# A change to a kernel

A Trainium2 kernel in raw Bass. Each change is traced through the code before it is run; then its result is given, and at the end why.

## The inputs

From the reference program:

~~~python
kernel_name = 'mk_audio_tower_d1_tok_aud1d512_r4_f5ffe8'
~~~

The reference program's inputs, by name, type and shape:

~~~text
x: float32 [64, 4000]
L0_attn_W_in: float32 [644, 128]
L0_attn_conv_w: float32 [384, 1, 4]
L0_attn_conv_b: float32 [384]
L0_attn_dt_bias: float32 [4]
L0_attn_A_log: float32 [4]
L0_attn_D: float32 [4]
L0_attn_norm_w: float32 [256]
L0_attn_W_out: float32 [128, 256]
L0_ffn_gate_w: float32 [128, 16]
L0_ffn_w1: float32 [16, 128, 512]
L0_ffn_b1: float32 [16, 512]
L0_ffn_w2: float32 [16, 512, 128]
L0_ffn_b2: float32 [16, 128]
L0_ffn_sw1: float32 [128, 512]
L0_ffn_sb1: float32 [512]
L0_ffn_sw2: float32 [512, 128]
L0_ffn_sb2: float32 [128]
~~~

## The kernel

This version passes the check below. Parts that the changes do not touch are left out, as marked.

~~~python
from contextlib import ExitStack
import numpy as np
import concourse.bass as bass
from concourse import mybir
F32 = mybir.dt.float32
F16 = mybir.dt.float16
BF16 = mybir.dt.bfloat16
I32 = mybir.dt.int32
U32 = mybir.dt.uint32
ALU = mybir.AluOpType
ACT = mybir.ActivationFunctionType
AX = mybir.AxisListType
B, S = 64, 33
HOP = 128
NBLK = S + 1
TOK = 3 * S
T = -(-B // 3)
PAIRS = T // 2
BANKS = -(-T // 4)
PAIR = 2 * TOK
NTOK = B * S
D, DIN, NST, NH, HD = 128, 256, 64, 4, 64
E, HID, HC = 16, 512, 4
CAP = NTOK // E
EPS = 1e-5
MAIN = 128
LEFT = CAP - MAIN
NL = E * LEFT
SLOTB = 16
SLOTA = -(-CAP // SLOTB)
ROW = D + E
GROUPS = 3
# ... lines 33 to 37 left out
XCUT = ((0, 2), (2, 6), (6, 12), (12, 17), (17, 22))
NORM1 = ((0, 8), (8, 16), (16, T))
N1_V = ((0, 2), (8, 10, 12), (16, 17, 18, 19, 20, 21))
# ... lines 41 to 50 stand in the diff
SEGC = 15
SEGS = -(-T * NH // SEGC)
WORK = 7500
HALF = E // 2
AHEAD = 10
JOINED = 8
TILES = ((0, 12), (12, T))
def program(nc, a):
    ctx = ExitStack()
    with ctx:
        def sb(name, shape, dt=F32):
            return ctx.enter_context(nc.sbuf_tensor(name, shape, dt))
        def sem(name):
            return ctx.enter_context(nc.semaphore(name))
        xT = sb("xT", [128, 2, T * TOK])
        wtok = sb("wtok", [128, D + 1])
# ... lines 67 to 73 stand in the diff
        dt_bias, a_log = rows[:, 0:NH], rows[:, NH:2 * NH]
        tri = sb("tri", [TOK, TOK])
        seg = sb("seg", [TOK, TOK + S])
        later, upto = seg[:, 0:TOK], seg[:, TOK:TOK + S]
        ident = sb("ident", [128, 128])
        ones = sb("ones", [128, GROUPS * TOK])
        gate_w = sb("gate_w", [128, E])
# ... lines 81 to 100 left out
        earlier = const(NL)
        own_e = const(E)
        invalid = const(1)
# ... lines 104 to 113 stand in the diff
        nmean, rstd, s_sum, s_dif, s_sq, s_var, shift = (small[:, n, :] for n in range(7))
        zero = sb("zero", [128, D])
        half_neg = sb("half_neg", [TOK, T])
        share = sb("share", [128, 1])
        eps2 = sb("eps2", [TOK, 2])
        dtw = sb("dtw", [TOK, 6, T * NH])
        dt_x, dt_abs, dt_exp, dt_log, dt, decay = (dtw[:, n, :] for n in range(6))
        rms = sb("rms", [TOK, 2, T])
# ... lines 122 to 145 left out
        yg = carve(128, 2, 2, PAIR)
        ysq2 = carve(128, 2, PAIR)
        ysq = carve(128, PAIR)
        ysq_last = carve(128, 2, PAIR)
# ... lines 150 to 157 left out
        stage = carve(TOK, 2, 2, D)
        xe = xT[:, 0, 0:E * CAP].rearrange("p (e c) -> p e c", e=E)
        ye = uT[:, 0:E * CAP].rearrange("p (e c) -> p e c", e=E)
        mx = sb("mx", [TOK, T])
        den = sb("den", [TOK, T])
        rden = sb("rden", [TOK, T])
        ex = sb("ex", [TOK, T, E])
# ... lines 165 to 207 left out
        ps = ctx.enter_context(nc.psum_tensor("ps", [128, 8, 512], F32))
        psf = ps[:, :, :].rearrange("p b n -> p (b n)")
        x_ld = {c: sem(f"x_ld{c}") for c, _ in XCUT}
        ld = {n: sem("ld_" + n) for n in (
# ... lines 212 to 214 left out
        var_ok, pow_ok, u_ok, uT_mm, uT_sb = sem("var_ok"), sem("pow_ok"), sem("u_ok"), sem("uT_mm"), sem("uT_sb")
        dt_mm, dtx_ok, log_ok, dec_ok, spread_ok, seg_mm, seg_ok, lm_ok = (sem(n) for n in (
            "dt_mm", "dtx_ok", "log_ok", "dec_ok", "spread_ok", "seg_mm", "seg_ok", "lm_ok"))
        v_step, a_step, p_step = sem("v_step"), sem("a_step"), sem("p_step")
        ua_ok, up_ok, u2a_ok, u2p_ok, shift_ok, mean_ok = (sem(n) for n in (
            "ua_ok", "up_ok", "u2a_ok", "u2p_ok", "shift_ok", "mean_ok"))
        prep_v, prep_p, exp_a_ok = sem("prep_v"), sem("prep_p"), sem("exp_a_ok")
        x_mm, bc_mm, z_mm, y_mm, xtr_mm, g_mm, o_mm = (sem(n) for n in (
            "x_mm", "bc_mm", "z_mm", "y_mm", "xtr_mm", "g_mm", "o_mm"))
        taps, gtri_ok, sq_ok, xrow_ok, o_sb = (sem(n) for n in (
            "taps", "gtri_ok", "sq_ok", "xrow_ok", "o_sb"))
        bc_ok, yg_ok, xs_ok, zs_ok, gm_ok, ysq_ok = (sem(n) for n in (
            "bc_ok", "yg_ok", "xs_ok", "zs_ok", "gm_ok", "ysq_ok"))
        conv_ok, tap1_zero, bc_zero, ysq_last_ok = (sem(n) for n in ("conv_ok", "tap1_zero", "bc_zero", "ysq_last_ok"))
        tap_v, tap0_ok, ms_ok, rms_ok = (sem(n) for n in ("tap_v", "tap0_ok", "ms_ok", "rms_ok"))
        h2_ok, st2_ok, u2_ok, u2T_mm, u2T_sb, hb_ok = (sem(n) for n in (
            "h2_ok", "st2_ok", "u2_ok", "u2T_mm", "u2T_sb", "hb_ok"))
        lg_mm, sm_v, sm_a, prob_ok, pT_mm, pT_sb, tab_st = (sem(n) for n in (
            "lg_mm", "sm_v", "sm_a", "prob_ok", "pT_mm", "pT_sb", "tab_st"))
        cmp_ok, sign_ok, even_ok, cnt_mm, srch_v, l1_mm, hid_ok, l2_mm, stg_ok = (sem(n) for n in (
# ... lines 235 to 240 stand in the diff
        zero_ok, odd_st, rank_ok = (sem(n) for n in ("zero_ok", "odd_st", "rank_ok"))
        added, joined = [sem("added0"), sem("added1")], sem("joined")
        hot_a = sem("hot_a")
        dg_ok, idx_mm, idx_ok, dgl_ok = sem("dg_ok"), sem("idx_mm"), sem("idx_ok"), sem("dgl_ok")
        left_idx_ok = sem("left_idx_ok")
        got_ld = [sem(f"got_ld{n}") for n in range(E + 1)]
        xe_mm, xe_sb, e1_mm, e1_ok, e2_mm, ye_ok, yt_mm, ys_ok = (sem(n) for n in (
            "xe_mm", "xe_sb", "e1_mm", "e1_ok", "e2_mm", "ye_ok", "yt_mm", "ys_ok"))
        yel_ok, left_ok, left_mm, dup_ok = sem("yel_ok"), sem("left_ok"), sem("left_mm"), sem("dup_ok")
# ... lines 250 to 253 left out
        def tile_of(ap, t, n=1):
            return ap[:, bass.ds(t * TOK, n * TOK)]
# ... lines 256 to 265 left out
        def seg_part(c):
            return slice(c * SEGC, min((c + 1) * SEGC, T * NH))
        def seg_bank(c):
            return ps[0:TOK, (7, 4, 5)[c % 3], 0:S * (min((c + 1) * SEGC, T * NH) - c * SEGC)]
        def first_pair(i):
# ... lines 271 to 276 stand in the diff
            return psf[0:TOK, bass.ds(t * 128, n * 128)]
        XA, XB, BC = ps[:, 0, 0:PAIR], ps[:, 0, PAIR:2 * PAIR], ps[:, 1, 0:PAIR]
        Z = ps[:, 2, 0:2 * PAIR]
# ... lines 280 to 293 stand in the diff
                if isinstance(name, int):
                    sp.dma_start(dst, a["xT"][:, :, name * TOK:key * TOK]).then_inc(x_ld[name], 16)
                    continue
                sp.dma_start(dst, a[name]).then_inc(ld[key], 16)
            sp.wait_ge(zero_ok, 1)
            sp.dma_start(odd_dram.rearrange("(p r) c -> p r c", r=B // 2),
# ... lines 300 to 305 stand in the diff
                sp.wait_ge(stg_ok, p - JOINED + 1)
                sp.dma_start(out[p * PAIR:(p + 1) * PAIR, :].rearrange("(j p) c -> p j c", p=TOK),
                             stage[:, p % 2, :, :]).then_inc(out_st[p % 2], 16)
            sp.wait_ge(stg_ok, PAIRS - JOINED)
            sp.dma_start(out[(PAIRS - 1) * PAIR:NTOK - S, :], stage[:, 0, 0, :]).then_inc(out_st[0], 16)
            sp.dma_start(out[NTOK - S:NTOK, :], stage[0:S, 0, 1, :]).then_inc(out_st[0], 16)
        @block.tensor
        def _(pe):
            def project(p):
                if pair(p) and pair(p - 1):
                    pe.wait_ge(taps, 3 * p)
                if pair(p):
                    pe.matmul(BC, w_in[:, 512:640], tile_of(uT, 2 * p, 2), start=True, stop=True).then_inc(bc_mm, 1)
                    for dst, c in ((XA, 256), (XB, 384)):
                        mm = pe.matmul(dst, w_in[:, c:c + 128], tile_of(uT, 2 * p, 2), start=True, stop=True)
                    mm.then_inc(x_mm, 1)
            def g_product(i, q):
# ... lines 323 to 325 left out
                for j in range(2):
                    mm = pe.matmul(G[:, j, :], bs_all[:, q, j * TOK:(j + 1) * TOK], cs_all[:, q, j * TOK:(j + 1) * TOK],
                                   start=True, stop=True)
                mm.then_inc(g_mm, 1)
            def turn_x(i, q):
                pe.wait_ge(xs_ok, i + 1)
                for j in range(2):
                    for c in range(2):
                        mm = pe.transpose(XR[:, j, c * 128:(c + 1) * 128], xs2[:, q, c, j * TOK:(j + 1) * TOK],
                                          ident[:, :])
                mm.then_inc(xtr_mm, 1)
            def gate(i):
                if pair(i - 1):
                    pe.wait_ge(zs_ok, i)
                for c in range(2):
                    mm = pe.matmul(Z[:, c * PAIR:(c + 1) * PAIR], w_in[:, c * 128:(c + 1) * 128],
                                   tile_of(uT, 2 * i, 2), start=True, stop=True)
                mm.then_inc(z_mm, 1)
            def block_mm(i, q):
# ... lines 345 to 352 left out
                if pair(i) and not ahead and not second_pair(i):
                    turn_x(i, q)
                    gate(i)
                if pair(i):
                    if pair(i - 1):
                        pe.wait_ge(yg_ok, i)
                    else:
                        pe.wait_ge(seg_ok, SEGS)
# ... lines 361 to 376 stand in the diff
                        if pair(i - 3):
# ... lines 378 to 386 stand in the diff
                    pe.wait_ge(gm_ok, i + 1)
                    pe.wait_ge(xrow_ok, i + 1)
                    for j in range(2):
                        for hh in range(NH):
                            mm = pe.matmul(Y[64 * (hh % 2):64 * (hh % 2) + 64, hh // 2, j * TOK:(j + 1) * TOK],
                                           xrow[:, j, hh * HD:(hh + 1) * HD], gm[:, j, hh, :], start=False, stop=(j == 1))
                    mm.then_inc(y_mm, 1)
# ... lines 394 to 405 left out
            def turn_tiles(k):
                t0, t1 = NORM1[k]
# ... lines 408 to 412 left out
            def dt_logits(k):
                for t in range(*NORM1[k]):
                    pe.wait_ge(uT_sb, t // 4 + 1)
                    mm = pe.matmul(ps[0:TOK, 6, t * NH:(t + 1) * NH], tile_of(uT, t), w_in[:, 640:644],
# ... lines 417 to 419 left out
            pe.wait_ge(ld["w_in"], 16)
            pe.wait_ge(uT_sb, 2)
            project(0)
            dt_logits(0)
            turn_tiles(1)
# ... lines 425 to 432 stand in the diff
                if c >= 3:
                    pe.wait_ge(seg_ok, c - 2)
                pe.matmul(seg_bank(c), later, spread[:, seg_part(c), :].rearrange("p t n -> p (t n)"),
# ... lines 436 to 447 stand in the diff
                mm.then_inc(l1_mm, 1)
            def l2(p, parts=(0, 1)):
                pe.wait_ge(hid_ok, p + 1)
                if p >= 2 + JOINED:
                    pe.wait_ge(stg_ok, p - 1 - JOINED)
                elif p >= 2:
                    pe.wait_ge(rows_ok, p - 1)
                for j in parts:
                    for c in range(HC):
                        mm = pe.matmul(ps[0:TOK, 4 + p % 2, j * D:(j + 1) * D], hid[:, p % 2, c, j * TOK:(j + 1) * TOK],
# ... lines 458 to 468 stand in the diff
                    elif t in N2_A:
# ... lines 470 to 499 stand in the diff
            for m in range(DIGITS):
# ... lines 501 to 506 stand in the diff
                    l1(m // 2 + 2)
            pe.wait_ge(tot_ok, 1)
# ... lines 509 to 512 left out
            for k in range(2):
                pe.wait_ge(pos_ok, k + 1)
                for g in range(GROUPS):
                    mm = pe.matmul(posT[:, g, :, :], pos[:, k, g, :], ident16[:, :].rearrange("p (j e) -> p j e", e=E),
                                   start=(k + g == 0), stop=(k == 1 and g == GROUPS - 1))
            mm.then_inc(posT_mm, 1)
            l1(10)
            l2(9)
            def list_part(k, n):
                pe.wait_ge(hot_ok, 2 * k + n + 1)
                es = slice(HALF * k, HALF * (k + 1))
                for t in range(*TILES[n]):
                    mm = pe.matmul(ps[:, 6 + k, 0:HALF * SLOTA], hotB[:, es, :, t].rearrange("p e n -> p (e n)"),
# ... lines 526 to 528 left out
            def index_column(k):
                pe.wait_ge(dg_ok, k + 1)
                pe.wait_ge(hid_ok, 10)
                for n in range(SLOTA - 1):
                    mm = pe.matmul(ps[:, 2 + k, 0:HALF], slide16[:, MAIN - SLOTB * n:2 * MAIN - SLOTB * n],
# ... lines 534 to 555 left out
            def first(e):
# ... lines 557 to 560 left out
            def layer1(e):
# ... lines 562 to 567 left out
                for c in range(HC):
                    mm = pe.matmul(ps[:, b + c // 2, (c % 2) * CAP:(c % 2 + 1) * CAP], w1[:, e, c * 128:(c + 1) * 128],
# ... lines 570 to 602 left out
        def _(act):
# ... lines 604 to 639 left out
            def block_act(i, q, part=None):
# ... lines 641 to 647 left out
                if pair(i - 1) and not last(i - 1):
# ... lines 649 to 651 left out
                    act.activation(ysq2[:, :, :], yg[:, 1 - q, :, :], ACT.Square).then_inc(sq_ok, 1)
                if part is not None:
# ... lines 654 to 666 stand in the diff
                act.wait_ge(h_sb, 2 * (k + 1))
                for t in N1_A[k]:
                    act.activation(u[:, t, 0:D], h[:, t, :], ACT.Identity, scale=rstd[:, t:t + 1],
                                   bias=shift[:, t:t + 1]).then_inc(ua_ok, 1)
            def keep_turned(g, turned, kept):
                n = min(4, T - 4 * g)
                act.wait_ge(turned, 4 * g + n)
                act.activation(tile_of(uT, 4 * g, n).rearrange("p (t c) -> p t c", t=n),
                               psf[:, g * 512:g * 512 + n * 128].rearrange("p (t c) -> p t c", t=n)[:, :, 0:TOK],
                               ACT.Copy).then_inc(kept, 1)
# ... lines 677 to 704 left out
            def norm2(tiles):
                for t in tiles:
                    act.wait_ge(shift_ok, 4 + sum(t >= t1 for _, t1 in NORM2))
                    act.activation(table[:, t, 0:D], h[:, t, :], ACT.Identity, scale=rstd[:, t:t + 1],
                                   bias=shift[:, t:t + 1]).then_inc(u2a_ok, 1)
            for i in range(3):
                block_act(i, i % 2)
            with act.Fori(0, (PAIRS - 4) // 2) as r:
                for q in range(2):
                    block_act(2 * r + (3 + q), (3 + q) % 2)
            block_act(PAIRS - 2, (PAIRS - 2) % 2)
# ... lines 716 to 733 stand in the diff
                q = p % 2
                for c in part:
                    g_ = act.activation(hid[:, q, c, :], ps[:, 2 * q + c // 2, (c % 2) * PAIR:(c % 2 + 1) * PAIR],
                                        ACT.Gelu_apprx_tanh, bias=sb1[:, c:c + 1])
                if HC - 1 in part:
                    g_.then_inc(hid_ok, 1)
            def copy_rows(p):
# ... lines 741 to 743 left out
                act.activation(stage[:, p % 2, :, :].rearrange("p j c -> p (j c)"), ps[0:TOK, 4 + p % 2, 0:2 * D],
                               ACT.Copy).then_inc(rows_ok, 1)
            act.activation(hid[:, 0, 0, 0:1], ident[:, 0:1], ACT.Gelu_apprx_tanh).then_inc(a_step, 1)
# ... lines 747 to 750 left out
            for m in range(DIGITS):
                act.wait_ge(srch_v, 4 * m + 1)
                with nc.allow_low_precision(reason="whole numbers up to 297"):
                    act.activation(signs, ge[:, :, :], ACT.Sign, bias=cand[:, 4:5].bitcast(F32),
# ... lines 755 to 760 stand in the diff
            gelu(9, (0, 1, 2, 3))
            gelu(10, (0, 1, 2, 3))
            act.wait_ge(l2_mm, PAIRS)
# ... lines 764 to 773 left out
        def _(pool):
# ... lines 775 to 783 left out
            def root(k, t0, t1):
                pool.wait_ge(var_ok, k)
                pool.tensor_tensor(rstd[:, t0:t1], s_var[:, t0:t1], half_neg[:, t0:t1], ALU.pow).then_inc(pow_ok, 1)
                pool.wait_ge(mean_ok, k)
                pool.wait_ge(pow_ok, k)
                pool.tensor_tensor(shift[:, t0:t1], nmean[:, t0:t1], rstd[:, t0:t1], ALU.mult).then_inc(shift_ok, 1)
            def norm2(tiles):
                for t in tiles:
                    pool.tensor_scalar(table[:, t, 0:D], h[:, t, :], nmean[:, t:t + 1], rstd[:, t:t + 1],
                                       ALU.add, ALU.mult).then_inc(u2p_ok, 1)
            def norm1(k):
                pool.wait_ge(h_sb, 2 * (k + 1))
                for t in N1_P[k]:
                    pool.tensor_scalar(u[:, t, 0:D], h[:, t, :], nmean[:, t:t + 1], rstd[:, t:t + 1],
                                       ALU.add, ALU.mult).then_inc(up_ok, 1)
            root(1, *NORM1[0])
            norm1(0)
            root(2, *NORM1[1])
            norm1(1)
            root(3, *NORM1[2])
# ... lines 804 to 810 stand in the diff
            wo.then_inc(prep_v, 1)
            def last_add(p, k):
                if pair(p):
                    cc = (slice(2, 3), slice(0, 2))[k]
# ... lines 815 to 817 left out
                    pool.tensor_tensor(conv[:, cc, :], taps3[:, cc, :], tap1[:, cc, :], ALU.add).then_inc(conv_ok, 1)
# ... lines 819 to 821 left out
            pool.wait_ge(ld["consts"], 16)
# ... lines 823 to 826 left out
            pool.tensor_scalar(iota_b[:, :, :], iota16[0:TOK, :].unsqueeze(2).broadcast_to([TOK, SLOTB, T]), -MID, None,
                               ALU.add).then_inc(prep_p, 1)
            pool.tensor_copy(slide16[:, :], slide).then_inc(prep_p, 1)
            pool.memset(ones16[:, :], 1.0).then_inc(prep_p, 1)
            pool.tensor_copy(ident16[:, :], ident[:, :]).then_inc(prep_p, 1)
            def scale_decays(p):
                if pair(p):
                    pool.wait_ge(seg_ok, min((8 * p + 7) // SEGC + 1, SEGS) if isinstance(p, int) else SEGS)
                    part = decays[:, bass.ds(2 * NH * p, 2 * NH), :]
                    pool.tensor_tensor(part, part, dt[:, bass.ds(2 * NH * p, 2 * NH)].unsqueeze(2)
                                       .broadcast_to([TOK, 2 * NH, S]), ALU.mult).then_inc(lm_ok, 1)
            def block_pool(i, q, part=None):
                scale_decays(i + 1)
# ... lines 840 to 846 stand in the diff
                last_add(i + 2, 0)
                if part is not None:
                    part()
                if pair(i - 1) and not last(i - 1):
                    pool.wait_ge(sq_ok, i)
                    if pair(i - 2):
                        pool.wait_ge(o_mm, i - 1)
                    pool.tensor_tensor(ysq[:, :], ysq2[:, 0, :], ysq2[:, 1, :], ALU.add).then_inc(ysq_ok, 1)
                last_add(i + 2, 1)
# ... lines 856 to 859 left out
            for i in range(3):
                block_pool(i, i % 2)
            with pool.Fori(0, (PAIRS - 4) // 2) as r:
                for q in range(2):
# ... lines 864 to 872 stand in the diff
            pool.wait_ge(base_st, 16)
            eleven = out[0:JOINED * PAIR, :].rearrange("(n r) c -> n (r c)", r=11)
# ... lines 875 to 891 stand in the diff
                pool.indirect_dma_start(got[:, e, :], None, table_dram, bass.IndirectOffsetOnAxis(idx[:, e:e + 1], 0))\
                    .then_inc(got_ld[e], 16)
# ... lines 894 to 901 left out
            for n in range(2):
                pool.wait_ge(acc_st[n], 16 * ((JOINED + 1 - n) // 2))
# ... lines 904 to 922 left out
        def _(dve):
            done = [0]
            def chain(ins):
                done[0] += 1
                ins.then_inc(v_step, 1)
                dve.wait_ge(v_step, done[0])
# ... lines 929 to 940 left out
            def block_dve(i, q, part=None):
                if pair(i):
                    dve.wait_ge(g_mm, i + 1)
                    dve.tensor_tensor(g_tri[:, :, :], G, tri[:, :].unsqueeze(1).broadcast_to([TOK, 2, TOK]), ALU.mult)\
                       .then_inc(gtri_ok, 1)
                if pair(i - 1):
                    dve.wait_ge(y_mm, i)
                    dve.wait_ge(zs_ok, i)
                    if pair(i - 3):
                        dve.wait_ge(o_mm, i - 2)
                    dve.tensor_tensor(yg[:, 1 - q, :, :], Y, zs[:, :, :], ALU.mult).then_inc(yg_ok, 1)
                    if last(i - 1):
                        dve.wait_ge(yg_ok, PAIRS)
                        dve.tensor_tensor(ysq_last[:, :, :], yg[:, 1 - q, :, :], yg[:, 1 - q, :, :], ALU.mult)\
                           .then_inc(ysq_last_ok, 1)
                if pair(i):
                    dve.wait_ge(lm_ok, i + 1)
                    dve.wait_ge(gtri_ok, i + 1)
                    for j in range(2):
                        g_ = dve.tensor_tensor(
                            gm[:, j, :, :].rearrange("p h (s k) -> p h s k", k=S),
                            decays[:, bass.ds(2 * NH * i + j * NH, NH), :].unsqueeze(2).broadcast_to([TOK, NH, 3, S]),
                            g_tri[:, j, :].rearrange("p (s k) -> p s k", k=S).unsqueeze(1).broadcast_to([TOK, NH, 3, S]),
                            ALU.mult)
                    g_.then_inc(gm_ok, 1)
                earlier_taps(i + 2)
                if part is not None:
# ... lines 968 to 977 stand in the diff
            def variance(t0, t1):
                me, qe, mo, qo = (stats[:, t0:t1, k] for k in (1, 2, 4, 5))
                m_, s_, d_, q_, v_ = (ap[:, t0:t1] for ap in (nmean, s_sum, s_dif, s_sq, s_var))
                dve.tensor_tensor(d_, me, mo, ALU.subtract)
                dve.tensor_tensor(q_, qe, qo, ALU.add)
                chain(dve.tensor_tensor(s_, me, mo, ALU.add))
                dve.tensor_scalar(q_, q_, 1.0 / D, EPS, ALU.mult, ALU.add)
                dve.tensor_scalar(m_, s_, -0.5, None, ALU.mult).then_inc(mean_ok, 1)
                chain(dve.scalar_tensor_tensor(d_, d_, 0.25, d_, ALU.mult, ALU.mult))
                dve.tensor_tensor(v_, q_, d_, ALU.add).then_inc(var_ok, 1)
            def normalise(k, tiles, src, dst, ok):
                dve.wait_ge(pow_ok, k)
                dve.wait_ge(mean_ok, k)
                for t in tiles:
                    dve.tensor_scalar(dst[:, t, 0:D], src[:, t, :], nmean[:, t:t + 1], rstd[:, t:t + 1],
                                      ALU.add, ALU.mult).then_inc(ok, 1)
            def fold(k):
                t0, t1 = XCUT[k]
# ... lines 996 to 1023 left out
            dve.wait_ge(ld["cols"], 16)
            earlier_taps(0)
            dve.wait_ge(dt_mm, 1)
            dve.wait_ge(ld["rows"], 16)
# ... lines 1028 to 1033 stand in the diff
            dve.wait_ge(exp_a_ok, 1)
            chain(dve.scalar_tensor_tensor(tiles(decay), tiles(dt), -1.0, per_tile(exp_a[:, :]), ALU.mult, ALU.mult))
            dve.wait_ge(ld["seg"], 16)
            dve.wait_ge(uT_mm, T)
            for c in range(SEGS):
# ... lines 1039 to 1044 stand in the diff
                block_dve(i, i % 2)
            with dve.Fori(0, (PAIRS - 4) // 2) as r:
                for q in range(2):
                    block_dve(2 * r + (3 + q), (3 + q) % 2)
            def variance2(t0, t1):
# ... lines 1050 to 1071 stand in the diff
                              by_row(ex[:, 0:GROUPS * ROWS, :]),
                              by_row(over_e(rden[:, :])[:, 0:GROUPS * ROWS, :]), ALU.mult)
            dve.wait_ge(ld["consts"], 16)
            dve.tensor_scalar(prob[:, ROWS, :], ex[:, T - 1, :], rden[:, T - 1:T], invalid[0:TOK, :],
                              ALU.mult, ALU.add).then_inc(prob_ok, 1)
            dve.tensor_copy(cand[:, :], digit_i[:, 0, :]).then_inc(srch_v, 1)
            dve.tensor_tensor(table[:, :, D:ROW], ex[:, :, :], over_e(rden[:, :]), ALU.mult).then_inc(prob_ok, 1)
            def add_rows(p):
                dve.wait_ge(l2_mm, p + 1)
# ... lines 1081 to 1088 stand in the diff
            dve.tensor_scalar(even, pse[:, :, :].bitcast(I32), -2, None, ALU.bitwise_and).then_inc(even_ok, 1)
            thr = cand[:, :].bitcast(F32)
            dve.wait_ge(srch_v, 1)
            for m in range(DIGITS):
                for n, k in enumerate((1, 3)):
# ... lines 1094 to 1096 left out
                dve.tensor_tensor(settled[:, :], cand[:, 0:1].broadcast_to([128, 5]), digit_i[:, m + 1, :],
                                  ALU.bitwise_xor).then_inc(srch_v, 1)
# ... lines 1099 to 1226 left out
def constants():
# ... lines 1228 to 1233 left out
    wtok = np.concatenate([window[near, None] * mdct[near], (sign * window[far] / window[near])[:, None]], axis=1)
    r = np.arange(TOK)
    seq = r[:, None] // S == r[None, :] // S
    tri = (seq & (r[:, None] <= r[None, :])).astype(np.float32)
# ... lines 1238 to 1243 left out
    parts = [
        same, below,
        np.tile([k * 4.0 ** (DIGITS - 1 - m) if m < DIGITS else 0.0 for m in range(DIGITS + 1) for k in range(4)], (128, 1)),
        np.tile(np.array(patterns, np.uint32).view(np.float32).reshape(1, -1), (128, 1)),
        np.tile(np.arange(16.0), (128, 1)),
        q[:, None] + TOK * np.arange(T)[None, :] - float(VALUE0),
        q[:, None] // SLOTB == np.arange(HALF)[None, :],
        np.arange(NL)[None, :] < q[:, None],
        el[:, None] == np.arange(E)[None, :],
        -2.0 * (q >= S)[:, None], (NTOK + q)[:, None],
        q[:, None] % SLOTB == np.arange(LEFT)[None, :],
# ... lines 1255 to 1260 stand in the diff
        "ident": np.eye(128, dtype=np.float32),
        "consts": np.concatenate([np.asarray(p, np.float32) for p in parts], axis=1),
    }
def layout(i):
    x = np.zeros((3 * T, NBLK * HOP), np.float32)
# ... lines 1266 to 1271 left out
    cols = np.concatenate([
        i["L0_attn_norm_w"].reshape(2, 128).T, conv_w, i["L0_attn_conv_b"].reshape(3, 128).T,
        np.repeat(i["L0_attn_D"], HD).reshape(2, 128).T], axis=1)
    return {
        "xT": np.stack([half.transpose(2, 0, 1).reshape(HOP, T * TOK) for half in (near, far)], axis=1),
        "w_in": i["L0_attn_W_in"].T,
# ... lines 1278 to 1283 stand in the diff
        "sb2": np.tile(i["L0_ffn_sb2"], (TOK, 1)),
        "biases": np.concatenate([
            i["L0_ffn_sb1"].reshape(HC, 128).T, i["L0_ffn_b1"].reshape(E * HC, 128).T, i["L0_ffn_b2"].T], axis=1),
# ... lines 1287 to 1300 left out
~~~

## The check

Each version is built for the chip and then run in the instruction-level simulator with its race detector on. The run must end, and the outputs must be finite and agree with the reference within bounds. A version can fail by a data race, a semaphore race, a deadlock, NaN or inf, wrong values, a read of memory that it has not written, or a refusal by the build. The simulator fills memory that was never written with NaN and refuses most reads of bytes that still belong to an earlier tile.

## Change 1, to the kernel above

~~~diff
--- before.py
+++ after.py
@@ -41,10 +41,15 @@
 N1_A = ((1, 3, 4, 5), (9, 11, 13))
 N1_P = ((6, 7), (14, 15))
 IDLE_START, IDLE_TURN = 8, 6
-NORM2 = ((0, 12), (12, 16), (16, 20), (20, T))
-N2_V = (8, 9, 16, 18, 20)
-N2_A = (0, 1, 2, 3, 4, 5, 6, 7, 11, 12, 13, 14, 15, 17, 19, 21)
-N2_P = (10,)
+NORM2 = ((0, 12), (12, 14), (14, 20), (20, T))
+EARLY = 14
+DIRECT = T - EARLY
+N2_V = (8, 9)
+N2_A = (0, 1, 2, 3, 4, 5, 6, 7, 11, 12, 13, 14, 15, 16, 17)
+N2_P = (10, 18, 19, 20, 21)
+TURN2 = ((0, 4, 0), (4, 8, 1), (8, 12, 2), (12, 14, 3), (14, 18, 4), (18, T, 6))
+LOG = E
+OUT = LOG + D + 1
 DIGITS = 15
 ABOVE = -280.5
 ENOUGH = 8 * ABOVE + CAP - 0.5
@@ -67,7 +72,12 @@
         fold_r = wtok[:, D:D + 1]
         w_in = sb("w_in", [128, 644])
         w_out_raw = sb("w_out_raw", [128, 2, D])
-        w_out = sb("w_out", [128, 2, D])
+        w_out = sb("w_out", [128, 2, LOG + D])
+        w_nat = sb("w_nat", [128, DIN])
+        turned = sb("turned", [128, 128])
+        wg = sb("wg", [128, E])
+        sg = sb("sg", [TOK, E])
+        lgd = sb("lgd", [TOK, DIRECT, E])
         cols = sb("cols", [128, 19])
         norm_w, conv_w, conv_b, d_col = cols[:, 0:2], cols[:, 2:14], cols[:, 14:17], cols[:, 17:19]
         rows = sb("rows", [TOK, 8])
@@ -104,10 +114,11 @@
         dummy = const(1)
         left_b = const(LEFT)
         slide = const(2 * MAIN)
-        h = sb("h", [TOK, T, D])
+        h_row = sb("h_row", [TOK, T, LOG + D])
+        h = h_row[:, :, LOG:LOG + D]
         u = sb("u", [TOK, T, D])
         uT = sb("uT", [128, T * TOK])
-        o = sb("o", [TOK, T, D + 1])
+        o = sb("o", [TOK, T, OUT])
         table = sb("table", [TOK, T, ROW])
         stats = sb("stats", [TOK, T, 6])
         small = sb("small", [TOK, 8, T])
@@ -235,6 +246,7 @@
             "cmp_ok", "sign_ok", "even_ok", "cnt_mm", "srch_v", "l1_mm", "hid_ok", "l2_mm", "stg_ok"))
         out_st, rows_ok, base_st = [sem("out_st0"), sem("out_st1")], sem("rows_ok"), sem("base_st")
         bias_st = sem("bias_st")
+        rt_mm, rt_ok = sem("rt_mm"), sem("rt_ok")
         acc_st = [sem("acc_st0"), sem("acc_st1")]
         tot_ok, off_mm, pos_ok, posT_mm, hot_ok, lst_mm = (sem(n) for n in (
             "tot_ok", "off_mm", "pos_ok", "posT_mm", "hot_ok", "lst_mm"))
@@ -271,6 +283,8 @@
             return isinstance(i, int) and i == 0
         def second_pair(i):
             return isinstance(i, int) and i == 1
+        def routed(i):
+            return isinstance(i, int) and 2 * i >= EARLY
         def last(i):
             return isinstance(i, int) and i == PAIRS - 1
         def ps_h(t, n=1):
@@ -280,14 +294,14 @@
         G = ps[0:TOK, 3, 0:2 * TOK].rearrange("p (j k) -> p j k", j=2)
         Y = ps[:, 4:6, 0:PAIR]
         XR = ps[0:TOK, 6, :].rearrange("p (j c) -> p j c", j=2)
-        O, O_last = (ps[0:TOK, b, 0:2 * (D + 1)].rearrange("p (j c) -> p j c", j=2) for b in (7, 5))
+        O, O_last = (ps[0:TOK, b, 0:2 * OUT].rearrange("p (j c) -> p j c", j=2) for b in (7, 5))
         @block.sync
         def _(sp):
             for dst, name, key in (
                     (wtok[:, :], "wtok", "wtok"), *((xT[:, :, c * TOK:n * TOK], c, n) for c, n in XCUT), (w_in[:, :], "w_in", "w_in"),
-                    (ident[:, :], "ident", "ident"), (rows[:, :], "rows", "rows"), (tri[:, :], "tri", "tri"),
+                    (ident[:, :], "ident", "ident"), (turned[:, :], "turned", "gate"), (gate_w[:, :], "gate_w", "gate"), (rows[:, :], "rows", "rows"), (tri[:, :], "tri", "tri"),
                     (seg[:, :], "seg", "seg"), (cols[:, :], "cols", "cols"),
-                    (w_out_raw[:, :, :], "w_out", "w_out"), (gate_w[:, :], "gate_w", "gate"),
+                    (w_out_raw[:, :, :], "w_out", "w_out"), (w_nat[:, :], "w_nat", "gate"),
                     (consts[:, :], "consts", "consts"), (sw1[:, :], "sw1", "sw1"), (sw2[:, :, :], "sw2", "sw2"),
                     (sb2[:, :], "sb2", "sb2"), (biases[:, :], "biases", "biases"),
                     (w1[:, :, :], "w1", "w1"), (w2[:, :, :], "w2", "w2")):
@@ -300,6 +314,9 @@
                          zero[0:NTOK // (B // 2), :].unsqueeze(1).broadcast_to([NTOK // (B // 2), B // 2, D])).then_inc(odd_st, 16)
             sp.wait_ge(h2_ok, 2 * JOINED)
             sp.dma_start(out[0:JOINED * PAIR, :].rearrange("(t p) c -> p t c", p=TOK), h[:, 0:2 * JOINED, :]).then_inc(base_st, 16)
+            sp.wait_ge(u2_ok, len(N2_V))
+            sp.wait_ge(u2a_ok, len(N2_A))
+            sp.wait_ge(u2p_ok, len(N2_P))
             sp.wait_ge(prob_ok, 2)
             sp.dma_start(table_dram.rearrange("(t p) c -> p t c", p=TOK), table[:, :, :]).then_inc(tab_st, 16)
             for p in range(JOINED, PAIRS - 1):
@@ -361,16 +378,17 @@
                     for c in range(2):
                         pe.matmul(Y[:, c, :], skip[:, c, :], xs2[:, q, c, :], start=True, stop=False)
                 if pair(i - 2):
+                    c0 = 0 if routed(i - 2) else LOG
                     pe.wait_ge(yg_ok, i - 1)
                     if last(i - 2):
                         for j in range(2):
                             for c in range(2):
-                                pe.matmul(O_last[:, j, 0:D], yg[:, q, c, j * TOK:(j + 1) * TOK], w_out[:, c, :],
+                                pe.matmul(O_last[:, j, 0:LOG + D], yg[:, q, c, j * TOK:(j + 1) * TOK], w_out[:, c, :],
                                           start=(c == 0), stop=(c == 1))
                         pe.wait_ge(ysq_last_ok, 1)
                         for j in range(2):
                             for c in range(2):
-                                mm = pe.matmul(O_last[:, j, D:D + 1], ysq_last[:, c, j * TOK:(j + 1) * TOK], share[:, :],
+                                mm = pe.matmul(O_last[:, j, OUT - 1:OUT], ysq_last[:, c, j * TOK:(j + 1) * TOK], share[:, :],
                                                start=(c == 0), stop=(c == 1))
                     else:
                         pe.wait_ge(ysq_ok, i - 1)
@@ -378,9 +396,9 @@
                             pe.wait_ge(o_sb, i - 2)
                         for j in range(2):
                             for c in range(2):
-                                pe.matmul(O[:, j, 0:D], yg[:, q, c, j * TOK:(j + 1) * TOK], w_out[:, c, :],
+                                pe.matmul(O[:, j, c0:LOG + D], yg[:, q, c, j * TOK:(j + 1) * TOK], w_out[:, c, c0:LOG + D],
                                           start=(c == 0), stop=(c == 1))
-                            mm = pe.matmul(O[:, j, D:D + 1], ysq[:, j * TOK:(j + 1) * TOK], share[:, :],
+                            mm = pe.matmul(O[:, j, OUT - 1:OUT], ysq[:, j * TOK:(j + 1) * TOK], share[:, :],
                                            start=True, stop=True)
                     mm.then_inc(o_mm, 1)
                 if pair(i):
@@ -425,8 +443,20 @@
             turn_tiles(2)
             dt_logits(1)
             dt_logits(2).then_inc(dt_mm, 1)
+            pe.wait_ge(ld["gate"], 48)
+            pe.matmul(ps[:, 7, 128:128 + E], turned[:, :], gate_w[:, :], start=True, stop=True)
+            pe.matmul(ps[0:TOK, 7, 144:144 + E], ones[:, 0:TOK], gate_w[:, :], start=True, stop=True)
+            for c in range(2):
+                mm = pe.matmul(ps[:, 7, 160 + c * E:160 + (c + 1) * E], w_nat[:, c * 128:(c + 1) * 128], gate_w[:, :],
+                               start=True, stop=True)
+            mm.then_inc(rt_mm, 1)
             gate(0)
             project(1)
+            pe.wait_ge(rt_ok, 1)
+            for t in range(EARLY, T):
+                mm = pe.matmul(ps[0:TOK, 6, 128 + (t - EARLY) * E:128 + (t - EARLY + 1) * E], xT[:, 0, t * TOK:(t + 1) * TOK],
+                               wg[:, :], start=True, stop=True)
+            mm.then_inc(rt_mm, 1)
             pe.wait_ge(ld["seg"], 16)
             for c in range(SEGS):
                 pe.wait_ge(spread_ok, c + 1)
@@ -436,12 +466,14 @@
                           start=True, stop=True).then_inc(seg_mm, 1)
             project(2)
             g_product(0, 0)
+            pe.wait_ge(rt_ok, 2)
             turn_x(0, 0)
             pe.wait_ge(prep_v, 1)
             for i in range(3):
                 block_mm(i, i % 2)
             steady(pe, block_mm)
             def l1(p):
+                pe.wait_ge(u2T_sb, sum(t0 <= 2 * p + 1 for t0, _, _ in TURN2))
                 for c in range(HC):
                     mm = pe.matmul(ps[:, 2 * (p % 2) + c // 2, (c % 2) * PAIR:(c % 2 + 1) * PAIR],
                                    sw1[:, c * 128:(c + 1) * 128], tile_of(uT, 2 * p, 2), start=True, stop=True)
@@ -458,11 +490,11 @@
                                        sw2[:, c, :], start=(c == 0), stop=(c == HC - 1))
                 if 1 in parts:
                     mm.then_inc(l2_mm, 1)
-            pe.wait_ge(ld["gate"], 16)
             pe.wait_ge(zs_ok, PAIRS)
             pe.wait_ge(yg_ok, PAIRS)
             pe.wait_ge(ld["sw1"], 16)
-            def turn2(t0, t1):
+            def turn2(g):
+                t0, t1, bank = TURN2[g]
                 for t in range(t0, t1):
                     if t in N2_V:
                         pe.wait_ge(u2_ok, N2_V.index(t) + 1)
@@ -470,30 +502,31 @@
                         pe.wait_ge(u2a_ok, N2_A.index(t) + 1)
                     else:
                         pe.wait_ge(u2p_ok, N2_P.index(t) + 1)
-                    if t == 20:
-                        pe.wait_ge(o_sb, PAIRS)
-                    pe.transpose(psf[:, t * 128:t * 128 + TOK], table[:, t, 0:D], ident[0:TOK, 0:TOK]).then_inc(u2T_mm, 1)
-            def logits(t0, t1):
-                for t in range(t0, t1):
-                    pe.wait_ge(u2T_sb, t // 4 + 1)
+                    pe.transpose(ps[:, bank, (t - t0) * 128:(t - t0) * 128 + TOK], table[:, t, 0:D], ident[0:TOK, 0:TOK])\
+                        .then_inc(u2T_mm, 1)
+            def logits(g):
+                pe.wait_ge(u2T_sb, g + 1)
+                for t in range(*TURN2[g][0:2]):
                     mm = pe.matmul(ps[0:TOK, 6, t * E:(t + 1) * E], tile_of(uT, t), gate_w[:, :], start=True, stop=True)
                 return mm
-            turn2(0, 8)
-            logits(0, 4)
-            turn2(8, 12)
-            logits(4, 8)
-            turn2(12, 16)
-            logits(8, 16)
-            turn2(16, T)
-            logits(16, T).then_inc(lg_mm, 1)
+            turn2(0)
+            turn2(1)
+            turn2(2)
+            logits(0)
+            turn2(3)
+            logits(1)
+            logits(2)
+            logits(3).then_inc(lg_mm, 1)
             l1(0)
             l1(1)
+            turn2(4)
             pe.wait_ge(prob_ok, 1)
             for g in range(GROUPS):
                 mm = pe.transpose(ps[:, 7, g * TOK:(g + 1) * TOK],
                                   prob[:, 8 * g:8 * g + 8, :].rearrange("p t e -> p (t e)"), ident[0:TOK, 0:TOK])
             mm.then_inc(pT_mm, 1)
             pe.wait_ge(ld["sw2"], 16)
+            pe.wait_ge(u2T_sb, 5)
             l2(0)
             pe.wait_ge(prep_p, 11)
             pe.wait_ge(pT_sb, 1)
@@ -501,6 +534,8 @@
                 pe.wait_ge(cmp_ok, m + 1)
                 pe.wait_ge(sign_ok, m + 1)
                 pe.matmul(ps[:, 7, 0:3], same16[:, :], cnt[:, :], start=True, stop=True).then_inc(cnt_mm, 1)
+                if m == 5:
+                    turn2(5)
                 if m % 2:
                     l2((m + 1) // 2)
                 else:
@@ -654,13 +689,14 @@
                     part()
                 if pair(i - 2):
                     act.wait_ge(o_mm, i - 1)
-                    act.activation(o[:, bass.ds(2 * (i - 2), 2), :], O_last if last(i - 2) else O, ACT.Copy)\
+                    c0 = 0 if routed(i - 2) else LOG
+                    act.activation(o[:, bass.ds(2 * (i - 2), 2), c0:OUT], (O_last if last(i - 2) else O)[:, :, c0:OUT], ACT.Copy)\
                        .then_inc(o_sb, 1)
             act.preload_act_table_set("natural_log_exp_and_others")
             def keep_h(g):
                 n = min(4, T - 4 * g)
                 act.wait_ge(h_mm, 4 * g + n)
-                act.activation(h[:, 4 * g:4 * g + n, :].rearrange("p t c -> p (t c)"), ps_h(4 * g, n), ACT.Copy)\
+                act.activation(h[:, 4 * g:4 * g + n, :], ps_h(4 * g, n).rearrange("p (t c) -> p t c", t=n), ACT.Copy)\
                    .then_inc(h_sb, 1)
             def norm1(k):
                 act.wait_ge(shift_ok, k + 1)
@@ -716,18 +752,25 @@
             block_act(PAIRS - 1, (PAIRS - 1) % 2, lambda: norm2((0, 1)))
             block_act(PAIRS, PAIRS % 2, lambda: norm2((2, 3, 4, 5)))
             block_act(PAIRS + 1, (PAIRS + 1) % 2, lambda: norm2((6,)))
+            def keep_turned2(g):
+                t0, t1, bank = TURN2[g]
+                act.wait_ge(u2T_mm, t1)
+                act.activation(tile_of(uT, t0, t1 - t0).rearrange("p (t c) -> p t c", t=t1 - t0),
+                               ps[:, bank, 0:(t1 - t0) * 128].rearrange("p (t c) -> p t c", t=t1 - t0)[:, :, 0:TOK],
+                               ACT.Copy).then_inc(u2T_sb, 1)
             norm2((7, 11))
-            keep_turned(0, u2T_mm, u2T_sb)
-            keep_turned(1, u2T_mm, u2T_sb)
-            norm2((12, 13, 14, 15))
-            keep_turned(2, u2T_mm, u2T_sb)
-            keep_turned(3, u2T_mm, u2T_sb)
-            norm2((17, 19))
-            keep_turned(4, u2T_mm, u2T_sb)
-            norm2((21,))
-            keep_turned(5, u2T_mm, u2T_sb)
+            keep_turned2(0)
+            norm2((12, 13))
+            keep_turned2(1)
+            keep_turned2(2)
+            keep_turned2(3)
+            act.preload_act_table_set("natural_log_exp_and_others")
+            norm2((14, 15, 16, 17))
             act.wait_ge(sm_v, 1)
-            act.activation(ex[:, :, :], ex[:, :, :], ACT.Exp).then_inc(sm_a, 1)
+            act.activation(ex[:, 0:EARLY, :], ex[:, 0:EARLY, :], ACT.Exp).then_inc(sm_a, 1)
+            act.wait_ge(sm_v, 2)
+            act.activation(ex[:, EARLY:T, :], ex[:, EARLY:T, :], ACT.Exp).then_inc(sm_a, 1)
+            keep_turned2(4)
             act.wait_ge(ld["biases"], 16)
             def gelu(p, part):
                 act.wait_ge(l1_mm, p + 1)
@@ -755,6 +798,8 @@
                                    accum_out=cnt[:, 1:2]).then_inc(sign_ok, 1)
                 if m % 2:
                     gelu((m + 3) // 2, (0, 1))
+                    if m == 7:
+                        keep_turned2(5)
                 else:
                     gelu(m // 2 + 1, (2, 3))
                     copy_rows(m // 2)
@@ -804,7 +849,7 @@
             pool.wait_ge(ld["cols"], 16)
             pool.wait_ge(ld["w_out"], 16)
             for c in range(2):
-                pool.tensor_scalar(w_out[:, c, :], w_out_raw[:, c, :], norm_w[:, c:c + 1], None, ALU.mult)
+                pool.tensor_scalar(w_out[:, c, LOG:LOG + D], w_out_raw[:, c, :], norm_w[:, c:c + 1], None, ALU.mult)
             pool.wait_ge(ld["ident"], 16)
             for c in range(2):
                 wo = pool.tensor_scalar(skip[:, c, :], ident[:, :], d_col[:, c:c + 1], None, ALU.mult)
@@ -840,7 +885,7 @@
                 if pair(i - 3):
                     pool.wait_ge(o_sb, i - 2)
                     ms, rs = (rms[:, k, bass.ds(2 * (i - 3), 2)] for k in range(2))
-                    pool.tensor_tensor(ms, o[:, bass.ds(2 * (i - 3), 2), D], eps2[:, :], ALU.add)\
+                    pool.tensor_tensor(ms, o[:, bass.ds(2 * (i - 3), 2), OUT - 1], eps2[:, :], ALU.add)\
                         .then_inc(ms_ok, 1)
                     pool.wait_ge(ms_ok, i - 2)
                     pool.tensor_tensor(rs, ms, half_neg[:, 0:2], ALU.pow).then_inc(rms_ok, 1)
@@ -864,9 +909,8 @@
                     block_pool(2 * r + (3 + q), (3 + q) % 2)
             block_pool(PAIRS - 2, (PAIRS - 2) % 2, lambda: root(4, *NORM2[0]))
             block_pool(PAIRS - 1, (PAIRS - 1) % 2, lambda: norm2((10,)))
-            block_pool(PAIRS, PAIRS % 2)
+            block_pool(PAIRS, PAIRS % 2, lambda: root(5, *NORM2[1]))
             block_pool(PAIRS + 1, (PAIRS + 1) % 2)
-            root(5, *NORM2[1])
             block_pool(PAIRS + 2, (PAIRS + 2) % 2)
             root(6, *NORM2[2])
             root(7, *NORM2[3])
@@ -875,17 +919,32 @@
             pool.dma_start(eleven, a["sb2"][0:11, :].rearrange("(o r) c -> o (r c)", o=1).broadcast_to([JOINED * PAIR // 11, 11 * D]),
                            accum_op=ALU.add, max_dma_last_dim=11 * D * 4).then_inc(bias_st, 16)
             pool.wait_ge(ld["sb2"], 16)
-            pool.wait_ge(u2_ok, len(N2_V))
             pool.wait_ge(u2a_ok, len(N2_A))
-            for p in range(JOINED, PAIRS):
-                pool.wait_ge(srch_v, 4 * (p - JOINED + 1) + 1)
+            def round_of(m):
+                pool.wait_ge(srch_v, 4 * m + 1)
+            def shared_bias(p):
                 pool.tensor_tensor(h[:, 2 * p:2 * p + 2, :], h[:, 2 * p:2 * p + 2, :],
                                    sb2[:, :].unsqueeze(1).broadcast_to([TOK, 2, D]), ALU.add).then_inc(hb_ok, 1)
-            pool.wait_ge(bias_st, 16)
-            for p in range(JOINED):
+            def join_rows(p):
                 pool.wait_ge(rows_ok, p + 1)
                 pool.dma_start(out[p * PAIR:(p + 1) * PAIR, :].rearrange("(j p) c -> p j c", p=TOK),
                                stage[:, p % 2, :, :], accum_op=ALU.add).then_inc(acc_st[p % 2], 16)
+            pool.wait_ge(bias_st, 16)
+            round_of(1)
+            norm2((18, 19))
+            join_rows(0)
+            round_of(2)
+            norm2((20, 21))
+            round_of(3)
+            shared_bias(8)
+            join_rows(1)
+            round_of(4)
+            pool.wait_ge(u2p_ok, len(N2_P))
+            shared_bias(9)
+            round_of(5)
+            shared_bias(10)
+            for p in range(2, JOINED):
+                join_rows(p)
             pool.wait_ge(tab_st, 16)
             def fetch(e):
                 pool.wait_ge(idx_ok, e // HALF + 1)
@@ -968,10 +1027,11 @@
                     part()
                 if pair(i - 3):
                     dve.wait_ge(rms_ok, i - 2)
+                    c0 = 0 if routed(i - 3) else LOG
                     for j in range(2):
-                        dve.scalar_tensor_tensor(h[:, 2 * (i - 3) + j, :], o[:, 2 * (i - 3) + j, 0:D],
-                                                 rms[:, 1, bass.ds(2 * (i - 3) + j, 1)], h[:, 2 * (i - 3) + j, :],
-                                                 ALU.mult, ALU.add).then_inc(h2_ok, 1)
+                        t = 2 * (i - 3) + j
+                        dve.scalar_tensor_tensor(h_row[:, t, c0:LOG + D], o[:, t, c0:LOG + D], rms[:, 1, bass.ds(t, 1)],
+                                                 h_row[:, t, c0:LOG + D], ALU.mult, ALU.add).then_inc(h2_ok, 1)
                     for j in range(2):
                         dve.wait_ge(h2_ok, 2 * (i - 3) + j + 1)
                         dve.bn_stats(stats[:, 2 * (i - 3) + j, :], h[:, 2 * (i - 3) + j, :]).then_inc(st2_ok, 1)
@@ -1028,6 +1088,13 @@
             per_tile = lambda ap: ap.unsqueeze(1).broadcast_to([TOK, T, NH])
             tiles = lambda ap: ap.rearrange("p (t h) -> p t h", h=NH)
             dve.tensor_tensor(tiles(dt_x), tiles(ps[0:TOK, 6, 0:T * NH]), per_tile(dt_bias), ALU.add).then_inc(dtx_ok, 1)
+            dve.wait_ge(rt_mm, 1)
+            dve.tensor_copy(wg[:, :], ps[:, 7, 128:128 + E])
+            dve.tensor_copy(sg[:, :], ps[0:TOK, 7, 144:144 + E])
+            for c in range(2):
+                wo = dve.tensor_scalar(w_out[:, c, 0:LOG], ps[:, 7, 160 + c * E:160 + (c + 1) * E], norm_w[:, c:c + 1], None,
+                                       ALU.mult)
+            wo.then_inc(rt_ok, 1)
             dve.wait_ge(dtx_ok, 1)
             dve.wait_ge(log_ok, 1)
             chain(dve.scalar_tensor_tensor(dt, dt_x, 0.0, dt_log, ALU.max, ALU.add))
@@ -1039,6 +1106,9 @@
                 n = min((c + 1) * SEGC, T * NH) - c * SEGC
                 dve.tensor_tensor(spread[:, seg_part(c), :], decay[:, seg_part(c)].unsqueeze(2).broadcast_to([TOK, n, S]),
                                   upto.unsqueeze(1).broadcast_to([TOK, n, S]), ALU.mult).then_inc(spread_ok, 1)
+            dve.wait_ge(rt_mm, 2)
+            dve.tensor_copy(h_row[:, EARLY:T, 0:LOG], ps[0:TOK, 6, 128:128 + DIRECT * E].rearrange("p (t e) -> p t e", e=E))\
+               .then_inc(rt_ok, 1)
             earlier_taps(1)
             dve.wait_ge(ld["tri"], 16)
             for i in range(3):
@@ -1050,22 +1120,35 @@
                 dve.wait_ge(st2_ok, t1)
                 variance(t0, t1)
             block_dve(PAIRS - 2, (PAIRS - 2) % 2, lambda: variance2(*NORM2[0]))
-            block_dve(PAIRS - 1, (PAIRS - 1) % 2, lambda: normalise(4, (8, 9), h, table, u2_ok))
-            block_dve(PAIRS, PAIRS % 2, lambda: variance2(*NORM2[1]))
+            def variance_and_norm():
+                variance2(*NORM2[1])
+                normalise(4, (8, 9), h, table, u2_ok)
+            block_dve(PAIRS - 1, (PAIRS - 1) % 2, variance_and_norm)
+            block_dve(PAIRS, PAIRS % 2)
             block_dve(PAIRS + 1, (PAIRS + 1) % 2)
             variance2(*NORM2[2])
             block_dve(PAIRS + 2, (PAIRS + 2) % 2)
             variance2(*NORM2[3])
-            normalise(6, (16, 18), h, table, u2_ok)
-            normalise(7, (20,), h, table, u2_ok)
+            over_e = lambda ap: ap.unsqueeze(2).broadcast_to([TOK, ap.shape[1], E])
+            first, rest = slice(0, EARLY), slice(EARLY, T)
+            dve.wait_ge(mean_ok, 7)
+            chain(dve.tensor_tensor(lgd[:, :, :], over_e(nmean[:, rest]), sg[:, :].unsqueeze(1).broadcast_to([TOK, DIRECT, E]),
+                                    ALU.mult))
+            dve.tensor_tensor(lgd[:, :, :], lgd[:, :, :], h_row[:, rest, 0:LOG], ALU.add).then_inc(v_step, 1)
+            done[0] += 1
             dve.wait_ge(lg_mm, 1)
+            lg = ps[0:TOK, 6, 0:EARLY * E].rearrange("p (t e) -> p t e", e=E)
+            chain(dve.tensor_reduce(mx[:, first], lg, AX.X, ALU.max))
+            dve.tensor_tensor(ex[:, first, :], lg, over_e(mx[:, first]), ALU.subtract).then_inc(sm_v, 1)
+            dve.wait_ge(pow_ok, 7)
+            chain(dve.tensor_tensor(lgd[:, :, :], lgd[:, :, :], over_e(rstd[:, rest]), ALU.mult))
+            chain(dve.tensor_reduce(mx[:, rest], lgd[:, :, :], AX.X, ALU.max))
+            dve.tensor_tensor(ex[:, rest, :], lgd[:, :, :], over_e(mx[:, rest]), ALU.subtract).then_inc(sm_v, 1)
             dve.wait_ge(prep_p, 4)
-            lg = ps[0:TOK, 6, 0:T * E].rearrange("p (t e) -> p t e", e=E)
-            over_e = lambda ap: ap.unsqueeze(2).broadcast_to([TOK, T, E])
-            chain(dve.tensor_reduce(mx[:, :], lg, AX.X, ALU.max))
-            dve.tensor_tensor(ex[:, :, :], lg, over_e(mx[:, :]), ALU.subtract).then_inc(sm_v, 1)
-            dve.wait_ge(sm_a, 1)
-            chain(dve.tensor_reduce(den[:, :], ex[:, :, :], AX.X, ALU.add))
+            for k, part in enumerate((first, rest)):
+                dve.wait_ge(sm_a, k + 1)
+                last_sum = dve.tensor_reduce(den[:, part], ex[:, part, :], AX.X, ALU.add)
+            chain(last_sum)
             chain(dve.reciprocal(rden[:, :], den[:, :]))
             by_row = lambda ap: ap.rearrange("p (j g) e -> p j g e", g=GROUPS)
             dve.tensor_tensor(prob[:, :, :].rearrange("p (g j) e -> p j g e", g=GROUPS)[:, 0:ROWS, :, :],
@@ -1081,8 +1164,8 @@
                 dve.wait_ge(acc_st[p % 2], 16 * ((JOINED + 1 - p % 2) // 2))
                 if p >= JOINED + 2:
                     dve.wait_ge(out_st[p % 2], 16 * ((p - JOINED) // 2))
-                dve.tensor_tensor(stage[:, p % 2, :, :].rearrange("p j c -> p (j c)"), ps[0:TOK, 4 + p % 2, 0:2 * D],
-                                  h[:, 2 * p:2 * p + 2, :].rearrange("p j c -> p (j c)"), ALU.add).then_inc(stg_ok, 1)
+                dve.tensor_tensor(stage[:, p % 2, :, :], ps[0:TOK, 4 + p % 2, 0:2 * D].rearrange("p (j c) -> p j c", j=2),
+                                  h[:, 2 * p:2 * p + 2, :], ALU.add).then_inc(stg_ok, 1)
             dve.wait_ge(pT_mm, 1)
             dve.tensor_copy(pse[:, :, :].rearrange("p g n -> p (g n)"), ps[:, 7, 0:GROUPS * TOK]).then_inc(pT_sb, 1)
             dve.wait_ge(pT_sb, 1)
@@ -1255,6 +1338,7 @@
         np.arange(2 * MAIN)[None, :] == MAIN + q[:, None] % SLOTB]
     return {
         "wtok": wtok.astype(np.float32),
+        "turned": wtok[:, 0:HOP].T.astype(np.float32),
         "tri": tri,
         "seg": np.concatenate([seq & (r[:, None] > r[None, :]), r[:, None] % S <= np.arange(S)[None, :]],
                               axis=1).astype(np.float32),
@@ -1278,6 +1362,7 @@
         "cols": cols,
         "rows": np.tile(np.concatenate([i["L0_attn_dt_bias"], i["L0_attn_A_log"]]), (TOK, 1)),
         "w_out": i["L0_attn_W_out"].T.reshape(2, 128, D).transpose(1, 0, 2),
+        "w_nat": i["L0_attn_W_out"],
         "gate_w": i["L0_ffn_gate_w"],
         "sw1": i["L0_ffn_sw1"],
         "sw2": i["L0_ffn_sw2"].reshape(HC, 128, D).transpose(1, 0, 2),
~~~

### Trace

1. Inventory, in diff order.
- Constants: NORM2 regrouped, EARLY=14, DIRECT=8, N2_V/A/P reassigned, TURN2 with banks 0,1,2,3,4,6, LOG=16, OUT=145.
- Buffers: w_out widened to 144; new w_nat, turned, wg, sg, lgd; h becomes a view of h_row (row 144); o rows 145.
- New semaphores rt_mm, rt_ok; helper `routed`; O and O_last are 290 columns wide.
- Sync: three loads on `ld["gate"]`; three extra waits before the table store.
- PE: products in banks 7 and 6, a routed o matmul, turn2/logits by group, waits in l1, turn2(4) and turn2(5) moved later.
- ACT: o copy, keep_h, keep_turned2, split Exp. Pool: w_out columns, rms column, root(5) moved, tail rewritten.
- DVE: wg/sg/w_out fill, h_row fill, widened residual add, split softmax, add_rows shapes. Host: turned, w_nat.

2. Loads. Keys turned, gate_w and w_nat each add 16 to `ld["gate"]`; PE waits 48, the full sum, and the old wait for 16 is removed, so no partial count is relied on. turned is 128x128, and w_nat is W_out as [128,256], consistent with `W_out.T.reshape(2,128,D)`.

3. Arithmetic of the direct logits. `turned.T @ gate_w` gives wtok·G, and xT tile.T times that gives the input part of h·G. `w_nat[:, c].T @ gate_w` times norm_w gives the extra w_out columns. `ones.T @ gate_w` gives column sums on 99 rows. Then (h·G + nmean·sum)·rstd equals the normalised logit, since nmean is -0.5 times a sum of two half means. Values agree up to fp32 rounding.

4. Who writes `ones` before this earlier read? The writer stands in lines left out; the point cannot be settled from the printed lines. The folding of xT[:,0] is likewise left out, but the h matmuls use the input tiles earlier in PE order.

5. Bank 7, columns 128 to 191. PE increments rt_mm to 1, DVE waits 1, reads the bank and increments rt_ok on its last fill. PE waits rt_ok 1 before seg chunk 0 reuses bank 7. Each product is a single start=True group, so clearing bits costs nothing. w_out 0:16 is written by DVE and 16:144 by Pool, disjointly; DVE has already waited `ld["cols"]` for norm_w.

6. Bank 6, columns 128 to 255. DVE's dt_x read of bank 6 precedes the rt_ok increment PE waits for. DVE waits rt_mm 2, copies to h_row, and PE waits rt_ok 2 before turn_x puts XR there. Can this cycle? project(2) wants taps needing earlier_taps(1), behind the h_row copy on DVE; that copy wants rt_mm 2, issued before the seg loop. No cycle. project(1) needs taps for pair 0, and DVE's earlier_taps(0) precedes the new block.

7. Does `routed` agree on all engines? Printed loops run 3 trips of two, i=3..8, where i is an expression and c0=16. ACT in the loop handles pairs up to 6; i=9..12 are ints, pairs 7..10, routed. DVE handles i-3: i=9 is pair 6 (tiles 12, 13, not routed), i=10 is pair 7. PE's `steady` body is left out; its `last(i-2)` test needs an int at i=12, and 9 to 11 are not visible. Under the matching split, O columns 0:16 are written exactly for the pairs copied and added. h_row 0:16 is initialised only for tiles 14..21, the ones read.

8. PSUM group in O: 145*2=290 floats, one bank. For each j, c=0 starts, c=1 accumulates, and only then does column 144 start anew, so bit clearing does not break an open sum.

9. Statistics. var_ok 4 (tiles 0..11) is in DVE block 9 and needs st2_ok 12, given by block 8. var_ok 5 in block 10 needs 14, given at the end of block 9. Pool root(5) in block 11 follows. var 6 follows block 12 (tiles 18, 19), var 7 block 13. ACT thresholds are 4 for t<12, 5 for 12 and 13, 6 for 14..17: matching. normalise(4) waits pow_ok 4 from Pool block 9, with no reverse wait there.

10. Turning. ACT order 0..7,11,12,13,14..17 equals N2_A, so index waits name the right tile. Groups give u2T_mm 4, 8, 12, 14, 18, 22, as keep_turned2 waits. l1(0) waits only u2T_sb 1: could it overwrite bank 1 unread? logits(3) has already waited u2T_sb 4 on PE, so banks 0..3 are drained. turn2(4) uses bank 4, whose Y reader is covered by yg_ok PAIRS; l2(0) waits u2T_sb 5 before writing bank 4.

11. The removed wait `o_sb, PAIRS` protected bank 5. l2(1) writes bank 5 now only after prob_ok 1, which needs rstd of tiles 20 and 21, hence rms and o_sb 11. Covered.

12. Softmax. DVE chains lgd; the bare increment with `done[0] += 1` is covered by the chain wait on mx. pow_ok 7 precedes rstd. ACT's Exp on ex 0:14 and DVE's write of ex 14:22 are disjoint. den for each part follows sm_a 1 and 2, and the chained last sum covers both. ACT's Exp precedes keep_turned2(4), while PE's turn2(4) needs only earlier ACT work: no loop.

13. Bank 6 at m=5. DVE read the logits before prob_ok 1, which PE has passed, so turn2(5) may overwrite. It waits u2p_ok 5: Pool makes tiles 20, 21 after srch_v 9 and join_rows(0), which needs rows_ok 1 from ACT at m=0, which needs l2(0). All precede m=5. ACT drains bank 6 at m=7; l1(9) at m=14 waits u2T_sb 6, before list_part reuses bank 6.

14. Pool tail. The removed u2_ok wait covered DVE reads of h; DVE now normalises only tiles 8 and 9, which shared_bias never touches. Tiles 16, 17 are covered by u2a_ok 15, tiles 18..21 by u2p_ok 5. join_rows(1) after srch_v 13 serves copy_rows(3) at m=6; join_rows(2) after srch_v 21 serves copy_rows(4) at m=8. The table store now waits u2_ok 2, u2a_ok 15, u2p_ok 5 and prob_ok 2, so every column is written.

15. Space grows by 1408+1408+128+1024+512+64+64+512 = 5120 bytes per partition; the total cannot be formed from the printed lines. Strided h is handled in keep_h and add_rows by 3-D forms. Pool touches no PSUM in the new lines, as the Trainium skill requires.

16. No fault follows from the printed lines. The riskiest new access is turn2(5) into bank 6 in mid-search, closed by `pe.wait_ge(prob_ok, 1)` before and `u2T_sb` in l1(9) after. The writer of `ones`, `steady` and the total space remain unseen. The forecast is a pass.

Verdict before the run: it passes the check (chance of passing: 77 in 100).

### Result

The version passed the check.

## Why change 1 passed

A near version failed with a data race:

~~~text
RaceCondition: Single-core race (core 0)
WRITE(h_row) without proper synchronization with prior op READ(h_row) which is Pool instruction #110, but this WRITE is only synchronized with Pool instructions through #107.
[cut]
~~~

From that version to this one:

~~~diff
--- before.py
+++ after.py
@@ -940,7 +940,7 @@
             join_rows(1)
             round_of(4)
+            pool.wait_ge(u2p_ok, len(N2_P))
             shared_bias(9)
             round_of(5)
-            pool.wait_ge(u2p_ok, len(N2_P))
             shared_bias(10)
             for p in range(2, JOINED):
~~~

The place where the near version broke is the Pool tail. `N2_P = (10, 18, 19, 20, 21)` gives Pool the normalisation of tiles 18 to 21, so `norm2((18, 19))` reads `h` there. Then `shared_bias(9)` writes `h[:, 18:20, :]` and `shared_bias(10)` writes tiles 20 and 21, in place.

`round_of(4)` waits only for `srch_v` to reach 17, which says nothing about those Pool reads. The line that does is `pool.wait_ge(u2p_ok, len(N2_P))`: five increments, one per normalised tile. Here it stands before `shared_bias(9)`.

In the near version it stood after `round_of(5)`, so it protected only `shared_bias(10)`. The message reports a write of `h_row` unsynchronised with a Pool read, #110, being ordered only through #107. The write is likely `shared_bias(9)` and the read likely `norm2` of tile 18 or 19; the message names neither line. Before the change, Pool's `norm2` read only tile 10, which the in-place bias addition on tiles 16 to 21 does not touch.

The deciding rule follows from the message together with the one-line repair: the checker does not take Pool program order as ordering a write after a read. The Trainium skill's GPSIMD page says consecutive Pool instructions are no barrier between different cores. Both operands here start at partition 0, so the same core serves the same partitions. Harm on a chip is not run.

The trace in hindsight. The forecast was right. Step 14 decided it with "tiles 18..21 by u2p_ok 5", the wait that the near version had placed too late for tiles 18 and 19. It did not spell out that the wait must precede `shared_bias(9)`, and step 16 named the bank 6 reuse as riskiest instead.



Step 4 (writer of `ones`), the `steady` part of step 7 and the space total of step 15 rested on left-out lines. The pass settles for the checker that these hold; it settles nothing about the chip. The timing of `copy_rows` in step 14 also leaned on an unprinted body.

To carry over. When a change moves reads of a buffer onto Pool and a later Pool instruction writes that buffer in place, check that a wait that covers those reads, or an explicit drain, stands before the first overlapping write, not merely before the last one.
